# Patch embedding, rotary attention and top-two routing into gated expert layers

A Trainium2 kernel in raw Bass, and a series of changes to it. Each change is traced through the code, then its result is given.

PE forms the patch tokens, which join the text rows in `h_all`; 16 tiles of two images each then pass through a software pipeline of six peeled iterations, a `Fori` loop of two trips with four iterations each, and seven tail iterations. PE, ACT, DVE and Pool share the attention and routing stages through PSUM banks and small SBUF buffers. For each tile Pool issues two indirect DMAs that scatter `rows` into the DRAM tensor `slots` at the indices in `slot`, each adding 16 to `s_disp`. SP then loads 480 rows per expert, the engines run the gated expert, and Pool adds the weighted rows into `out` with accumulating indirect DMAs. Order between the engines comes from semaphores, and many of the thresholds are computed from the iteration or expert number.

## The inputs

The reference program's inputs, by name, type and shape:

~~~text
x: float32 [32, 64, 64, 3]
txt: float32 [32, 32, 192]
L0_tok_W: float32 [768, 192]
L0_tok_b: float32 [192]
L0_tok_pos_emb: float32 [16, 192]
L0_attn_Wq: float32 [192, 192]
L0_attn_bq: float32 [192]
L0_attn_Wk: float32 [192, 192]
L0_attn_bk: float32 [192]
L0_attn_Wv: float32 [192, 192]
L0_attn_bv: float32 [192]
L0_attn_Wo: float32 [192, 192]
L0_attn_bo: float32 [192]
L0_ffn_gate_w: float32 [8, 192]
L0_ffn_w13: float32 [8, 1024, 192]
L0_ffn_w2: float32 [8, 192, 512]
L0_ffn_norm_w: float32 [8, 192]
~~~

## The kernel

This version passes the check below. Parts that the changes do not touch are left out, as marked.

~~~python
from contextlib import ExitStack
import numpy as np
import concourse.bass as bass
from concourse import mybir
F32 = mybir.dt.float32
BF16 = mybir.dt.bfloat16
U32 = mybir.dt.uint32
ALU = mybir.AluOpType
ACT = mybir.ActivationFunctionType
AX = mybir.AxisListType
P = 128
B, IMG, PATCH, CH = 32, 64, 16, 3
NPATCH = (IMG // PATCH) ** 2
PDIM = PATCH * PATCH * CH
PK = PDIM // P
NTXT = 32
S = NPATCH + NTXT
D = 192
D0, D1 = P, D - P
HEADS, HD = 12, 16
HG = HEADS // 4
NT = B // 2
HALF = 64
N = B * S
E, H = 8, 512
MH = H // P
CAP = -(-5 * 2 * N // (4 * E))
CC, CR = 4, CAP // 4
ROW = D + E + 2
W_COL, ID_COL, RMS_COL = D, D + E, D + E + 1
SPP = E * CAP // P
FAR = 1.0e5
LN_EPS, RMS_EPS = 1e-5, 1e-6
assert CAP == 480 and N == 1536
def shape_constants():
    c = {}
    half = D // 2
    inv = (1.0 / np.float32(10000.0) ** (np.arange(half, dtype=np.float32) * np.float32(2.0) / np.float32(D))).astype(np.float32)
    ang = (np.arange(S, dtype=np.float32)[:, None] * inv[None, :]).astype(np.float32)
    cos, sin = np.cos(ang), np.sin(ang)
# ... lines 41 to 51 left out
    c["mask"] = np.tile(mask, (1, HEADS))
    live = np.zeros(P, bool)
    live[:S] = live[HALF:HALF + S] = True
    experts = np.tile(np.arange(E, dtype=np.float32), (P, 1))
    gap = np.where(live, 0.0, FAR).astype(np.float32)[:, None]
    ids = np.full((P, NT), FAR, np.float32)
    for t in range(NT):
        ids[0:S, t] = (2 * t) * S + np.arange(S)
        ids[HALF:HALF + S, t] = (2 * t + 1) * S + np.arange(S)
    power = np.full((P, NT), -0.5, np.float32)
    power = np.concatenate([power, np.full((P, 2), RMS_EPS / 4, np.float32)], axis=1)
    spare = (N + np.arange(E * CAP) % CAP).reshape(P, SPP).astype(np.float32)
# ... lines 64 to 69 left out
EXP0, GAP0, POW0 = 0, E, E + 1
EPS0 = POW0 + NT
IDS0 = EPS0 + 2
SPARE0 = IDS0 + NT
SMALL = SPARE0 + SPP
PEEL = 6
STEPS = {"B": 1, "C": 1, "R1": 3, "R2": 8}
def build(nc, patches, txt, posb, tokb, tokw, wqkv, wo, gate, w13, w2, normw,
          rope, mask, small, order, ident, out):
    slots = nc.dram_tensor("slots", (E * CAP, ROW), F32, kind="Internal").ap()
    fused = nc.dram_tensor("patch_tokens", (B * NPATCH, D), F32, kind="Internal").ap()
    with ExitStack() as ctx:
        def sb(name, shape, dt=F32):
            return ctx.enter_context(nc.sbuf_tensor(name, shape, dt))
        def sem(name):
            return ctx.enter_context(nc.semaphore(name))
# ... lines 86 to 100 left out
        gate_sb = sb("gate_sb", [P, 2, E])
        zero_sb = sb("zero_sb", [P, SPP, ROW])
        h_all = sb("h_all", [P, NT, D])
        stats = sb("stats", [P, NT, 6])
        mv = sb("mv", [P, NT, 2])
        ve1 = sb("ve1", [P, NT])
        rstd1 = sb("rstd1", [P, NT])
        xn = sb("xn", [P, D])
        xT0 = sb("xT0", [P, 2, 2, HALF])
# ... lines 110 to 143 left out
        posk = sb("posk", [P, 2, 2, E])
        pk = sb("pk", [P, 4])
        base = sb("base", [P, 4])
        over = sb("over", [P, 4])
        gapd = sb("gapd", [P, 2])
        ratio = sb("ratio", [P, 2])
        total = sb("total", [P, 2])
        wts = sb("wts", [P, 2, 2])
        wk = sb("wk", [P, 2, 2, E])
        slot = sb("slot", [P, 4], U32)
        w13a_sb = sb("w13a_sb", [P, 2, 2 * H])
        w13b_sb = sb("w13b_sb", [D1, 2, 2 * H])
        w2_sb = sb("w2_sb", [P, 2, MH, D])
        nw0_sb = sb("nw0_sb", [P, E])
        nw1_sb = sb("nw1_sb", [D1, E])
        zs = sb("zs", [CR, 2, CC, ROW])
        zn = sb("zn", [CR, CC, D])
        z0 = sb("z0", [P, 2, CAP])
        z1 = sb("z1", [D1, 2, CAP])
        sg = sb("sg", [P, 2, CAP])
        hT = sb("hT", [P, MH, CAP])
        yx = sb("yx", [CR, CC, D])
        yw = sb("yw", [CR, CC, D])
        tok = sb("tok", [CR, 2, CC], U32)
        bank = [ctx.enter_context(nc.psum_tensor(f"bank{i}", [P, 512], F32)) for i in range(8)]
        s_patch = sem("patch_in"); s_tokw = sem("tokw_in"); s_posb = sem("posb_in")
        s_const = sem("const_in"); s_wqkv = sem("wqkv_in"); s_wo = sem("wo_in")
        s_txt = sem("txt_in"); s_slots0 = sem("slots_cleared"); s_ptok_out = sem("patch_tokens_out")
        s_ptok_in = sem("patch_tokens_in"); s_h_out = sem("h_out")
        s_zero = sem("zero_ready"); s_gaps = sem("gaps_ready"); s_ones = sem("ones_ready")
        s_pe_tok = sem("patch_product"); s_posum = sem("pos_bias_sum"); s_ptok = sem("patch_tokens_ready")
        s_order = sem("order_bf16"); s_stat = sem("stats_ready"); s_rstd1 = sem("rstd1_ready")
        s_pre = sem("vector_pre_step")
        s_xn = sem("xn_ready"); s_xt = sem("xn_turned"); s_xT = sem("xT_ready")
        s_qkv = sem("qkv_product"); s_rope = sem("rope_parts"); s_qk = sem("qk_ready")
        s_v = sem("v_ready"); s_qkt = sem("qk_turned"); s_qkT = sem("qkT_ready")
        sA = sem("vector_step_A")
        s_sc = sem("scores"); s_sh = sem("scores_shifted"); s_exp = sem("exp_ready")
        s_pt = sem("probs_turned"); s_pT = sem("pT_ready"); sB = sem("vector_step_B")
        s_scread = sem("scores_read")
        s_pv = sem("values_product"); s_att = sem("attention_ready"); s_ot = sem("attention_turned")
        s_oT = sem("oT_ready"); s_proj = sem("projection"); s_var2 = sem("variance2_ready")
        s_rstd2 = sem("rstd2_ready"); s_x2 = sem("x2_ready"); sC = sem("vector_step_C")
        s_res = sem("residual_added"); s_st2 = sem("statistics2"); s_mv2 = sem("mean_variance2")
        s_x2t = sem("x2_turned"); s_x2T = sem("x2T_ready"); s_ssq = sem("square_sum")
        s_ms = sem("mean_square"); s_rms = sem("rms_ready"); s_gate = sem("logits")
        s_lg = sem("logits_copied"); s_top = sem("logits_sorted"); s_choice = sem("choice_ready")
        s_chosen = sem("chosen_ready"); s_diff = sem("logit_gap"); s_ratio = sem("ratio_ready")
        s_hots = sem("hots_ready"); s_pos = sem("positions"); s_slot = sem("slot_ready")
        s_disp = sem("dispatched"); sR1 = sem("vector_step_R1")
        sR2 = sem("vector_step_R2"); s_rowx = sem("row_x_ready")
        s_w = [sem("expert_weights_even"), sem("expert_weights_odd")]; s_nw = sem("norm_w_in")
        s_zs = [sem("slots_in_even"), sem("slots_in_odd")]
        s_zn = sem("z_scaled"); s_zt = sem("z_turned"); s_z = sem("z_ready")
        s_up = sem("up_product"); s_silu = sem("silu_ready"); s_hT = sem("hidden_ready")
        s_down = sem("down_product"); s_yx = sem("y_plus_x"); s_yw = sem("y_weighted")
        s_tok = sem("token_index"); s_add = sem("added")
        block = ctx.enter_context(nc.Block())
        def pipeline(eng, iteration):
            def stages(i):
                return ([0 <= i - k < NT for k in range(5)]
                        + [i % 2 == 1 and 5 <= i <= NT + 3, i % 2 == 0 and 6 <= i <= NT + 4])
            for i in range(PEEL):
                iteration(i, i // 2, i, i % 4, *stages(i))
            with eng.Fori(PEEL // 4, NT // 4 - 1) as turn:
                for k in range(PEEL, PEEL + 4):
                    iteration(turn * 4 + (k - 4), turn * 2 + (k // 2 - 2), PEEL, k % 4, *stages(k))
            for i in range(NT - 2, NT + 5):
                iteration(i, i // 2, i, i % 4, *stages(i))
        @block.sync
        def _(sp):
            sp.dma_start(patch_sb[:, 0:3, :], patches[:, 0:3, :]).then_inc(s_patch, 16)
            sp.dma_start(tokw_sb[:, :, :], tokw).then_inc(s_tokw, 16)
            sp.dma_start(patch_sb[:, 3:6, :], patches[:, 3:6, :]).then_inc(s_patch, 16)
            sp.dma_start(posb_sb[:, :], posb).then_inc(s_posb, 16)
            sp.dma_start(tokb_sb[:, :], tokb).then_inc(s_posb, 16)
            sp.dma_start(ident_sb[:, :], ident).then_inc(s_const, 16)
            sp.wait_ge(s_gaps, 1)
            tx = txt.rearrange("(t two) s d -> two s t d", two=2)
            for two in range(2):
                at = two * HALF + NPATCH
                sp.dma_start(h_all[at:at + NTXT, :, :], tx[two]).then_inc(s_txt, 16)
            sp.dma_start(rope_sb[:, :, :], rope.rearrange("p (a b) -> p a b", a=2)).then_inc(s_const, 16)
            sp.dma_start(mask_sb[:, :, :], mask.rearrange("p (a b) -> p a b", a=HEADS)).then_inc(s_const, 16)
            sp.dma_start(small_sb[:, :], small).then_inc(s_const, 16)
            sp.dma_start(orderf_sb[:, :], order).then_inc(s_const, 16)
            sp.dma_start(wqkv0_sb[:, :], wqkv[0:P, :]).then_inc(s_wqkv, 16)
            sp.dma_start(wqkv1_sb[:, :], wqkv[P:D + 1, :]).then_inc(s_wqkv, 16)
            sp.dma_start(wo0_sb[:, :], wo[0:P, :]).then_inc(s_wo, 16)
            sp.dma_start(wo1_sb[:, :], wo[P:D + 1, :]).then_inc(s_wo, 16)
            sp.dma_start(gate_sb[:, 0, :], gate[0:P, :]).then_inc(s_wo, 16)
            sp.dma_start(gate_sb[0:D1, 1, :], gate[P:D, :]).then_inc(s_wo, 16)
            sp.wait_ge(s_ptok, 4)
            sp.dma_start(fused.rearrange("(g p) d -> p g d", p=P), ptok_sb[:, :, :]).then_inc(s_ptok_out, 16)
            sp.wait_ge(s_ptok_out, 16)
            fu = fused.rearrange("(t two s) d -> two s t d", two=2, s=NPATCH)
            for two in range(2):
                sp.dma_start(h_all[two * HALF:two * HALF + NPATCH, :, :], fu[two]).then_inc(s_ptok_in, 16)
            sp.wait_ge(s_zero, 1)
            sp.dma_start(slots.rearrange("(p r) c -> p r c", p=P), zero_sb[:, :, :]).then_inc(s_slots0, 16)
            sp.dma_start(out[N:N + CAP, :].rearrange("(c p) d -> p c d", p=CR),
                         zero_sb[0:CR, 0:CC, 0:D]).then_inc(s_h_out, 16)
            sp.dma_start(nw0_sb[:, :], normw[0:P, :]).then_inc(s_nw, 16)
            sp.dma_start(nw1_sb[:, :], normw[P:D, :]).then_inc(s_nw, 16)
            def load_weights(e, par):
                sp.dma_start(w13a_sb[:, par, :], w13[bass.ds(e * D, P), :]).then_inc(s_w[par], 16)
                sp.dma_start(w13b_sb[:, par, :], w13[bass.ds(e * D + P, D1), :]).then_inc(s_w[par], 16)
                sp.dma_start(w2_sb[:, par, :, :],
                             w2[bass.ds(e * H, H), :].rearrange("(m p) d -> p m d", p=P)).then_inc(s_w[par], 16)
            def load_slots(e, par):
                sp.dma_start(zs[:, par, :, :],
                             slots[bass.ds(e * CAP, CAP), :].rearrange("(c p) r -> p c r", p=CR)).then_inc(s_zs[par], 16)
            load_weights(0, 0)
            load_weights(1, 1)
            sp.wait_ge(s_x2, NT)
            ho = out[0:N, :].rearrange("(b s) d -> b s d", s=S).rearrange("(t two) s d -> two s t d", two=2)
            for two in range(2):
                sp.dma_start(ho[two], h_all[two * HALF:two * HALF + S, :, :]).then_inc(s_h_out, 16)
            sp.wait_ge(s_disp, 32 * NT)
            load_slots(0, 0)
            load_slots(1, 1)
            with sp.Fori(1, E // 2) as pair:
                for par in range(2):
                    e = pair * 2
                    sp.wait_ge(s_down, 2 * (e + (par - 1)))
                    load_weights(e + par, par)
                    sp.wait_ge(s_yw, CC * (e + (par - 1)))
                    sp.wait_ge(s_tok, e + (par - 1))
                    load_slots(e + par, par)
        @block.tensor
        def _(pe):
            pe.wait_ge(s_tokw, 16)
            pe.wait_ge(s_patch, 32)
            for g in range(4):
                for k in range(PK):
                    mm = pe.matmul(bank[g][:, 0:D], patch_sb[:, k, g * P:(g + 1) * P], tokw_sb[:, k, :],
                                   start=(k == 0), stop=(k == PK - 1))
                mm.then_inc(s_pe_tok, 1)
            pe.wait_ge(s_const, 16 * 5)
            pe.wait_ge(s_wqkv, 32)
            pe.wait_ge(s_wo, 64)
            pe.wait_ge(s_ones, 1)
            pe.wait_ge(s_ptok, 4)
            def iteration(i, half, i0, quad, a, b, c, d, m, r1, r2):
                par = quad % 2
                if a:
# ... lines 290 to 328 left out
                        pe.wait_ge(s_v, 4 * i)
                    for two in range(2):
                        o = bank[5][:, two * D:(two + 1) * D]
                        pe.matmul(o, x0[:, two * P:(two + 1) * P], wqkv0_sb[:, 2 * D:3 * D], start=True, stop=False)
                        mm = pe.matmul(o, x1[:, two * P:(two + 1) * P], wqkv1_sb[:, 2 * D:3 * D], start=False, stop=True)
                    mm.then_inc(s_qkv, 1)
                if d:
                    pe.wait_ge(s_x2, i - 2)
                    if i0 >= 4:
                        pe.wait_ge(s_lg, i - 3)
                    if i0 >= 6 and not par:
                        pe.wait_ge(sR2, STEPS["R2"] * (half - 3) + 2)
                    pe.transpose(bank[7][:, 0:P], x2[:, 1 - par, 0:D0], ident_sb[:, :])
                    pe.transpose(bank[7][0:D1, P:2 * P], x2[:, 1 - par, D0:D], ident_sb[:, :]).then_inc(s_x2t, 1)
                if b:
                    pe.wait_ge(s_exp, i)
                    for p in range(HEADS // 2):
                        mm = pe.transpose(bank[p // 3][:, (p % 3) * P:(p % 3 + 1) * P],
                                          pr[:, 2 * p:2 * p + 2, :].rearrange("p a b -> p (a b)"), ident_sb[:, :])
                        if p % 3 == 2:
                            mm.then_inc(s_pt, 1)
                if c:
                    pe.wait_ge(s_att, i - 1)
                    pe.transpose(bank[6][:, 0:P], att[:, 0:D0], ident_sb[:, :])
                    pe.transpose(bank[6][0:D1, P:2 * P], att[:, D0:D], ident_sb[:, :]).then_inc(s_ot, 1)
                if a:
                    pe.wait_ge(s_qk, i + 1)
                    for r in range(2):
                        for g in range(HG):
                            mm = pe.transpose(bank[2 + r][:, g * P:(g + 1) * P],
                                              qk[:, r, 4 * g:4 * g + 4, :].rearrange("p a b -> p (a b)"), ident_sb[:, :])
                        mm.then_inc(s_qkt, 1)
                if d:
                    pe.wait_ge(s_x2T, i - 2)
                elif r1:
                    pe.wait_ge(s_lg, i - 3)
                if r1:
                    pe.wait_ge(s_hots, half - 1)
                    p0 = 2 * P
                    pe.matmul(bank[7][:, p0:p0 + E], order_sb[:, 0:P], hots[:, 0, :], start=True, stop=True)
                    pe.matmul(bank[7][:, p0 + E:p0 + 2 * E], order_sb[:, 0:P], hots[:, 1, :], start=True, stop=False)
                    pe.matmul(bank[7][:, p0 + E:p0 + 2 * E], order_sb[:, P:2 * P], hots[:, 0, :], start=False, stop=True)
                    pe.matmul(bank[7][:, p0 + 2 * E:p0 + 3 * E], order_sb[:, P:2 * P], hots[:, 0, :], start=True, stop=False)
                    pe.matmul(bank[7][:, p0 + 2 * E:p0 + 3 * E], order_sb[:, P:2 * P], hots[:, 1, :],
                              start=False, stop=True).then_inc(s_pos, 1)
                if d:
                    pe.matmul(bank[7][:, 0:E], x2T0[:, :], gate_sb[:, 0, :], start=True, stop=False)
                    pe.matmul(bank[7][:, 0:E], x2T1[:, :], gate_sb[0:D1, 1, :], start=False, stop=True).then_inc(s_gate, 1)
                if c:
                    pe.wait_ge(s_oT, i - 1)
                    pe.matmul(bank[6][:, 0:D], oT0[:, :], wo0_sb[:, :], start=True, stop=False)
                    pe.matmul(bank[6][:, 0:D], oT1[:, :], wo1_sb[:, :], start=False, stop=True).then_inc(s_proj, 1)
            pipeline(pe, iteration)
            def turn(e, par):
                pe.wait_ge(s_zn, CC * (e + 1))
                for c in range(CC):
                    pe.transpose(bank[4][:, c * CR:(c + 1) * CR], zn[:, c, 0:D0], ident_sb[0:CR, 0:CR])
                    mm = pe.transpose(bank[5][0:D1, c * CR:(c + 1) * CR], zn[:, c, D0:D], ident_sb[0:CR, 0:CR])
                mm.then_inc(s_zt, 1)
# ... lines 388 to 412 left out
            expert(0, 0, 0, True)
            expert(1, 1, 1, True)
            with pe.Fori(1, E // 2 - 1) as pair:
                expert(pair * 2, 2, 0, True)
                expert(pair * 2 + 1, 3, 1, True)
            expert(E - 2, E - 2, 0, True)
            expert(E - 1, E - 1, 1, False)
        @block.scalar
        def _(act):
            act.wait_ge(s_ones, 1)
            def iteration(i, half, i0, quad, a, b, c, d, m, r1, r2):
                par = quad % 2
                if a:
                    act.wait_ge(s_xt, i + 1)
                    if i0 >= 1:
                        act.wait_ge(s_qkv, i)
                    for n, xT, at in ((P, xT0, 0), (D1, xT1, P)):
                        turned = bank[4][0:n, at:at + P].rearrange("p (a c) -> p a c", a=2)
                        ins = act.copy(xT[0:n, :, :, :], turned.unsqueeze(2).to_broadcast([n, 2, 2, HALF]))
                    ins.then_inc(s_xT, 1)
                if d:
                    act.wait_ge(s_x2, i - 2)
                    if i0 >= 5:
                        act.wait_ge(s_ms, i - 4)
                    act.activation(squares[:, :], x2[:, 1 - par, :], ACT.Square, scale=D ** -0.5,
                                   accum_out=ssq[:, 1 - par:2 - par]).then_inc(s_ssq, 1)
                    if i0 >= 6:
                        act.wait_ge(s_disp, 32 * (i - 6))
                    act.copy(rows[:, (quad + 1) % 4, 0:D],
                             x2[:, 1 - par, :]).then_inc(s_rowx, 1)
                if r1:
                    act.wait_ge(s_diff, half - 1)
                    if i0 >= 6:
                        act.wait_ge(sR2, STEPS["R2"] * (half - 2))
                    act.activation(ratio[:, :], gapd[:, :], ACT.Exp).then_inc(s_ratio, 1)
                if b:
                    act.wait_ge(s_sh, i)
                    if i0 >= 2:
                        act.wait_ge(s_pt, 2 * (i - 1))
                    act.activation(pr[:, :, 0:S], sm[:, :].rearrange("p (h k) -> p h k", k=S), ACT.Exp).then_inc(s_exp, 1)
                if a:
                    act.wait_ge(s_qkv, i + 1)
                    if i0 >= 2:
                        act.wait_ge(s_pv, i - 1)
                    for two in range(2):
                        for odd in range(2):
                            lo = odd * HALF
                            act.copy(vbd[lo:lo + HALF, par, two, :, odd, 0:HD],
                                     bank[5][lo:lo + HALF, two * D:(two + 1) * D].rearrange(
                                         "p (a b d) -> p a b d", b=2, d=HD)[:, :, odd, :]).then_inc(s_v, 1)
                if b:
                    for r in range(2):
                        act.wait_ge(s_pt, 2 * (i - 1) + r + 1)
                        if r == 0 and i0 >= 3:
                            act.wait_ge(s_pv, i - 2)
# ... lines 468 to 491 left out
            def prepare(e, e0, par):
                act.wait_ge(s_zt, e + 1)
                if e0 >= 2:
                    act.wait_ge(s_up, MH * (e - 1))
                idx = e
                act.mul(z0[:, par, :], bank[4][:, 0:CAP], nw0_sb[:, bass.ds(idx, 1)]).then_inc(s_z, 1)
                act.mul(z1[:, par, :], bank[5][0:D1, 0:CAP], nw1_sb[:, bass.ds(idx, 1)]).then_inc(s_z, 1)
# ... lines 499 to 521 left out
        def _(dve):
            dve.memset(zero_sb[:, :, :], 0.0).then_inc(s_pre, 1)
            dve.wait_ge(s_pre, 1)
            dve.memset(xT1[D1:D1 + 1, :, :, :], 1.0)
# ... lines 526 to 540 left out
            dve.wait_ge(s_const, 16 * 5)
            dve.tensor_copy(zero_sb[:, :, ID_COL], small_sb[:, SPARE0:SPARE0 + SPP]).then_inc(s_zero, 1)
            dve.tensor_copy(order_sb[:, :], orderf_sb[:, :]).then_inc(s_order, 1)
            dve.wait_ge(s_gaps, 1)
            dve.wait_ge(s_txt, 32)
            dve.wait_ge(s_ptok_in, 32)
            for t in range(NT):
                ins = dve.bn_stats(stats[:, t, :], h_all[:, t, :])
            ins.then_inc(s_pre, 1)
            dve.wait_ge(s_pre, 3)
            for t in range(NT):
                ins = dve.bn_aggr(mv[:, t, :], stats[:, t, :])
            ins.then_inc(s_pre, 1)
# ... lines 554 to 556 left out
            def norm1(t, t0):
                if t0 >= 1:
                    dve.wait_ge(s_xt, t)
                dve.tensor_scalar(xn[:, :], h_all[:, bass.ds(t, 1), :].rearrange("p a d -> p (a d)"),
                                  mv[:, bass.ds(t, 1), 0], rstd1[:, bass.ds(t, 1)],
                                  ALU.subtract, ALU.mult).then_inc(s_xn, 1)
            def steps(sem_, name, t):
                k = [0]
                def link(ins, wait=True):
                    k[0] += 1
                    ins.then_inc(sem_, 1)
                    if wait:
                        dve.wait_ge(sem_, STEPS[name] * t + k[0])
                def done():
                    assert k[0] == STEPS[name], (name, k[0])
                return link, done
            norm1(0, 0)
            def iteration(i, half, i0, quad, a, b, c, d, m, r1, r2):
# ... lines 575 to 596 left out
                if r1:
                    link, done = steps(sR1, "R1", half - 2)
                    dve.tensor_tensor(gapd[:, :], top[:, :, 1], top[:, :, 0], ALU.subtract).then_inc(s_diff, 1)
                    ex = small_sb[:, EXP0:EXP0 + E].unsqueeze(1).to_broadcast([P, 4, E])
                    link(dve.tensor_tensor(hot[:, :, :, :].rearrange("p a b e -> p (a b) e"), ex,
                                           chosen[:, :].unsqueeze(2).to_broadcast([P, 4, E]), ALU.is_equal))
                    dve.tensor_tensor(hots[:, :, :], hot[:, :, 0, :], hot[:, :, 1, :], ALU.add).then_inc(s_hots, 1)
                    link(dve.tensor_scalar(base[:, :], chosen[:, :], float(CAP), small_sb[:, GAP0:GAP0 + 1],
                                           ALU.mult, ALU.add), wait=False)
                    link(dve.tensor_copy(over[:, :], chosen[:, :]), wait=False)
                    done()
                if r2:
                    link, done = steps(sR2, "R2", half - 3)
                    dve.wait_ge(s_pos, half - 2)
                    p0 = 2 * P
                    link(dve.tensor_tensor(pos[:, :, :], bank[7][:, p0:p0 + 2 * E].rearrange("p (a e) -> p a e", a=2),
                                           count[:, :].unsqueeze(1).to_broadcast([P, 2, E]), ALU.add))
                    link(dve.tensor_tensor(count[:, :], bank[7][:, p0 + 2 * E:p0 + 3 * E], count[:, :], ALU.add), wait=False)
                    dve.tensor_tensor(posk[:, :, :, :], hot[:, :, :, :],
                                      pos[:, :, :].unsqueeze(2).to_broadcast([P, 2, 2, E]), ALU.mult)
                    dve.wait_ge(s_ratio, half - 2)
                    link(dve.tensor_scalar(total[:, :], ratio[:, :], 1.0, None, ALU.add))
                    link(dve.tensor_reduce(pk[:, :], posk[:, :, :, :].rearrange("p a b e -> p (a b) e"), AX.X, ALU.add),
                         wait=False)
                    link(dve.reciprocal(wts[:, :, 0], total[:, :]))
                    link(dve.tensor_tensor(base[:, :], base[:, :], pk[:, :], ALU.add), wait=False)
                    dve.tensor_tensor(wts[:, :, 1], wts[:, :, 0], ratio[:, :], ALU.mult)
                    link(dve.tensor_scalar(over[:, :], pk[:, :], float(CAP), FAR, ALU.is_ge, ALU.mult))
                    if i0 >= 6:
                        dve.wait_ge(s_disp, 64 * (half - 3))
                    dve.tensor_tensor(slot[:, :],
                                      over[:, :], base[:, :], ALU.add)
                    link(dve.tensor_tensor(wk[:, :, :, :], hot[:, :, :, :],
                                           wts[:, :, :].unsqueeze(3).to_broadcast([P, 2, 2, E]), ALU.mult))
                    dve.tensor_tensor(rows[:, (quad + 2) % 4:(quad + 2) % 4 + 2, W_COL:W_COL + E], wk[:, :, 0, :], wk[:, :, 1, :],
                                      ALU.add).then_inc(s_slot, 1)
                    done()
                if b:
                    link, done = steps(sB, "B", i - 1)
                    dve.wait_ge(s_sc, i)
                    if i0 >= 2:
                        dve.wait_ge(s_exp, i - 1)
                    dve.tensor_tensor(sm[:, 0:8 * S], bank[0][:, 0:8 * S],
                                      mask_sb[:, 0:8, :].rearrange("p a b -> p (a b)"), ALU.add)
                    dve.tensor_tensor(sm[:, 8 * S:12 * S], bank[1][:, 0:4 * S],
                                      mask_sb[:, 8:12, :].rearrange("p a b -> p (a b)"), ALU.add).then_inc(s_scread, 1)
                    dve.wait_ge(s_scread, i)
                    sm3 = sm[:, :].rearrange("p (h k) -> p h k", k=S)
                    link(dve.tensor_reduce(mx[:, :], sm3, AX.X, ALU.max))
                    dve.tensor_tensor(sm3, sm3, mx[:, :].unsqueeze(2).to_broadcast([P, HEADS, S]),
                                      ALU.subtract).then_inc(s_sh, 1)
                    done()
                if a:
                    dve.wait_ge(s_qkv, i + 1)
                    if i0 >= 1:
                        dve.wait_ge(s_qk, i)
                    q2 = bank[4][:, 0:2 * D]
# ... lines 654 to 659 left out
                if c:
# ... lines 661 to 666 left out
                    dve.tensor_tensor(att[:, :].rearrange("p (h d) -> p h d", h=HEADS), o4[:, :, 0:HD],
                                      rden[:, :].unsqueeze(2).to_broadcast([P, HEADS, HD]),
                                      ALU.mult).then_inc(s_att, 1)
                if a and i0 + 1 < NT:
                    norm1(i + 1, i0 + 1)
                if c:
# ... lines 673 to 687 left out
            def scale(e, e0, par):
                dve.wait_ge(s_zs[par], 8 * (e - par) + 16)
                if e0 >= 1:
                    dve.wait_ge(s_zt, e)
                if e0 >= 2:
                    dve.wait_ge(s_add, 64 * (e - 1))
                dve.tensor_copy(tok[:, par, :], zs[:, par, :, ID_COL]).then_inc(s_tok, 1)
                for c in range(CC):
                    dve.tensor_scalar(zn[:, c, :], zs[:, par, c, 0:D], zs[:, par, c, RMS_COL:RMS_COL + 1],
                                      None, ALU.mult).then_inc(s_zn, 1)
            def expert(e, e0, par, more):
                if more:
                    scale(e + 1, e0 + 1, 1 - par)
                for m in range(MH):
                    dve.wait_ge(s_silu, MH * e + m + 1)
                    if e0 >= 1 and m == 0:
                        dve.wait_ge(s_down, 2 * e)
                    dve.tensor_tensor(hT[:, m, :], sg[:, m % 2, :], bank[2 * (m % 2) + 1][:, 0:CAP],
                                      ALU.mult).then_inc(s_hT, 1)
                for r in range(2):
                    dve.wait_ge(s_down, 2 * e + r + 1)
                    if e0 >= 1 and r == 0:
                        dve.wait_ge(s_yw, CC * e)
                    dve.tensor_tensor(yx[:, 2 * r:2 * r + 2, :],
                                      bank[6 + r][0:CR, 0:2 * D].rearrange("p (a d) -> p a d", a=2),
                                      zs[:, par, 2 * r:2 * r + 2, 0:D], ALU.add).then_inc(s_yx, 1)
            scale(0, 0, 0)
            expert(0, 0, 0, True)
            expert(1, 1, 1, True)
            with dve.Fori(1, E // 2 - 1) as pair:
                expert(pair * 2, 2, 0, True)
                expert(pair * 2 + 1, 3, 1, True)
            expert(E - 2, E - 2, 0, True)
            expert(E - 1, E - 1, 1, False)
        @block.gpsimd
        def _(pool):
            pool.memset(h_all[32:64, :, :], 0.0)
            pool.memset(h_all[96:P, :, :], 0.0).then_inc(s_gaps, 1)
            pool.wait_ge(s_const, 16 * 5)
            pool.wait_ge(s_stat, 1)
            pool.tensor_tensor(rstd1[:, :], ve1[:, :], small_sb[:, POW0:POW0 + NT], ALU.pow).then_inc(s_rstd1, 1)
            pool.wait_ge(s_slots0, 16)
            def iteration(i, half, i0, quad, a, b, c, d, m, r1, r2):
                par = quad % 2
                if d:
                    q = 1 - par
                    pool.wait_ge(s_ssq, i - 2)
                    pool.tensor_tensor(ms[:, q:q + 1], ssq[:, q:q + 1], small_sb[:, EPS0:EPS0 + 1],
                                       ALU.add).then_inc(s_ms, 1)
                    pool.wait_ge(s_ms, i - 2)
                    if i0 >= 6:
                        pool.wait_ge(s_disp, 32 * (i - 6))
                        pool.wait_ge(s_ms, i - 2)
                    r = (quad + 1) % 4
                    pool.tensor_copy(rows[:, r, ID_COL:ID_COL + 1], small_sb[:, bass.ds(i + (IDS0 - 3), 1)])
                    pool.tensor_tensor(rows[:, r, RMS_COL:RMS_COL + 1], ms[:, q:q + 1],
                                       small_sb[:, POW0:POW0 + 1], ALU.pow).then_inc(s_rms, 1)
                if a:
                    pool.wait_ge(s_rope, i + 1)
                    if i0 >= 1:
                        pool.wait_ge(s_qkt, 2 * i)
                    if i0 == PEEL:
                        pool.wait_ge(s_hots, half - 2)
                        pool.wait_ge(s_rowx, i - 5)
                    pool.tensor_tensor(qk[:, :, :, 0:HD].rearrange("p a h d -> p (a h) d"),
                                       rc[:, :].rearrange("p (h d) -> p h d", d=HD),
                                       rs[:, :].rearrange("p (h d) -> p h d", d=HD), ALU.add).then_inc(s_qk, 1)
                for t, q in ([(i - 6, par)] if i0 >= 6 else []) + ([(i - 5, 1)] if i0 == NT + 4 else []):
                    pool.wait_ge(s_ones, 1)
                    pool.wait_ge(s_slot, half - 2)
                    pool.wait_ge(s_rms, t + 1)
                    pool.wait_ge(s_rowx, t + 1)
                    for k in range(2):
                        pool.indirect_dma_start(
                            out=slots, out_offset=bass.IndirectOffsetOnAxis(
                                ap=slot[:, 2 * q + k:2 * q + k + 1], axis=0),
                            in_=rows[:, (quad + 2 + (q - par)) % 4, :], in_offset=None,
                            bounds_check=E * CAP - 1, oob_is_err=False).then_inc(s_disp, 16)
                if c:
                    pool.wait_ge(s_var2, i - 1)
                    if i0 >= 3:
                        pool.wait_ge(s_x2, i - 2)
                    pool.tensor_tensor(rstd2[:, :], ve2[:, :], small_sb[:, POW0:POW0 + 1],
                                       ALU.pow).then_inc(s_rstd2, 1)
            pipeline(pool, iteration)
            pool.wait_ge(s_h_out, 48)
            for e in range(E):
                pool.wait_ge(s_tok, e + 1)
                if e >= 1:
                    pool.wait_ge(s_add, 64 * e)
                for c in range(CC):
                    pool.wait_ge(s_yw, CC * e + c + 1)
                    pool.indirect_dma_start(
                        out=out, out_offset=bass.IndirectOffsetOnAxis(ap=tok[:, e % 2, c:c + 1], axis=0),
                        in_=yw[:, c, :], in_offset=None,
                        bounds_check=N + CAP - 1, oob_is_err=True, compute_op=ALU.add).then_inc(s_add, 16)
            pool.wait_ge(s_add, 64 * E)
_INS = ["patches", "txt", "posb", "tokb", "tokw", "wqkv", "wo", "gate", "w13", "w2", "normw",
        "rope", "mask", "small", "order", "ident"]
def kernel(x, txt, L0_tok_W, L0_tok_b, L0_tok_pos_emb, L0_attn_Wq, L0_attn_bq, L0_attn_Wk, L0_attn_bk,
# ... lines 788 to 794 left out
    arrays = {
        "patches": flat.transpose(1, 0, 2),
        "txt": a["txt"],
        "posb": np.tile(a["L0_tok_pos_emb"], (P // NPATCH, 1)),
        "tokb": np.tile(a["L0_tok_b"][None, :], (P, 1)),
# ... lines 800 to 812 left out
    for name in _INS:
        arr = np.ascontiguousarray(arrays[name])
        feeds[f"in_{name}"] = arr
        args.append(nc.dram_tensor(f"in_{name}", arr.shape, mybir.dt.from_np(arr.dtype), kind="ExternalInput").ap())
    args.append(nc.dram_tensor("out_rows", (N + CAP, D), F32, kind="ExternalOutput").ap())
# ... lines 818 to 821 left out
~~~

## The check

Each version is built for the chip and then run in the instruction-level simulator with its race detector on. The run must end, and the outputs must be finite and agree with the reference within bounds. A version can fail by a data race (a PSUM bank conflict among them), a semaphore race, a deadlock, NaN or inf, wrong values, a read of memory that it has not written, or a refusal by the build. The simulator fills memory that was never written with NaN and refuses most reads of bytes that still belong to an earlier tile.

## Change 1, to the kernel above

This one passes the check and is taken as given; some later changes start from it.

~~~diff
--- before.py
+++ after.py
@@ -190,7 +190,7 @@
         s_lg = sem("logits_copied"); s_top = sem("logits_sorted"); s_choice = sem("choice_ready")
         s_chosen = sem("chosen_ready"); s_diff = sem("logit_gap"); s_ratio = sem("ratio_ready")
         s_hots = sem("hots_ready"); s_pos = sem("positions"); s_slot = sem("slot_ready")
-        s_disp = sem("dispatched"); sR1 = sem("vector_step_R1")
+        s_disp = sem("slots_written"); sR1 = sem("vector_step_R1")
         sR2 = sem("vector_step_R2"); s_rowx = sem("row_x_ready")
         s_w = [sem("expert_weights_even"), sem("expert_weights_odd")]; s_nw = sem("norm_w_in")
         s_zs = [sem("slots_in_even"), sem("slots_in_odd")]
~~~

## Change 2, on top of change 1

~~~diff
--- before.py
+++ after.py
@@ -168,7 +168,7 @@
         bank = [ctx.enter_context(nc.psum_tensor(f"bank{i}", [P, 512], F32)) for i in range(8)]
         s_patch = sem("patch_in"); s_tokw = sem("tokw_in"); s_posb = sem("posb_in")
         s_const = sem("const_in"); s_wqkv = sem("wqkv_in"); s_wo = sem("wo_in")
-        s_txt = sem("txt_in"); s_slots0 = sem("slots_cleared"); s_ptok_out = sem("patch_tokens_out")
+        s_txt = sem("txt_in"); s_ptok_out = sem("patch_tokens_out")
         s_ptok_in = sem("patch_tokens_in"); s_h_out = sem("h_out")
         s_zero = sem("zero_ready"); s_gaps = sem("gaps_ready"); s_ones = sem("ones_ready")
         s_pe_tok = sem("patch_product"); s_posum = sem("pos_bias_sum"); s_ptok = sem("patch_tokens_ready")
@@ -240,7 +240,6 @@
             for two in range(2):
                 sp.dma_start(h_all[two * HALF:two * HALF + NPATCH, :, :], fu[two]).then_inc(s_ptok_in, 16)
             sp.wait_ge(s_zero, 1)
-            sp.dma_start(slots.rearrange("(p r) c -> p r c", p=P), zero_sb[:, :, :]).then_inc(s_slots0, 16)
             sp.dma_start(out[N:N + CAP, :].rearrange("(c p) d -> p c d", p=CR),
                          zero_sb[0:CR, 0:CC, 0:D]).then_inc(s_h_out, 16)
             sp.dma_start(nw0_sb[:, :], normw[0:P, :]).then_inc(s_nw, 16)
@@ -259,7 +258,7 @@
             ho = out[0:N, :].rearrange("(b s) d -> b s d", s=S).rearrange("(t two) s d -> two s t d", two=2)
             for two in range(2):
                 sp.dma_start(ho[two], h_all[two * HALF:two * HALF + S, :, :]).then_inc(s_h_out, 16)
-            sp.wait_ge(s_disp, 32 * NT)
+            sp.wait_ge(s_disp, 32 * NT + 16)
             load_slots(0, 0)
             load_slots(1, 1)
             with sp.Fori(1, E // 2) as pair:
@@ -437,7 +436,7 @@
                     act.activation(squares[:, :], x2[:, 1 - par, :], ACT.Square, scale=D ** -0.5,
                                    accum_out=ssq[:, 1 - par:2 - par]).then_inc(s_ssq, 1)
                     if i0 >= 6:
-                        act.wait_ge(s_disp, 32 * (i - 6))
+                        act.wait_ge(s_disp, 32 * (i - 6) + 16)
                     act.copy(rows[:, (quad + 1) % 4, 0:D],
                              x2[:, 1 - par, :]).then_inc(s_rowx, 1)
                 if r1:
@@ -723,10 +722,11 @@
         def _(pool):
             pool.memset(h_all[32:64, :, :], 0.0)
             pool.memset(h_all[96:P, :, :], 0.0).then_inc(s_gaps, 1)
+            pool.wait_ge(s_zero, 1)
+            pool.dma_start(slots.rearrange("(p r) c -> p r c", p=P), zero_sb[:, :, :]).then_inc(s_disp, 16)
             pool.wait_ge(s_const, 16 * 5)
             pool.wait_ge(s_stat, 1)
             pool.tensor_tensor(rstd1[:, :], ve1[:, :], small_sb[:, POW0:POW0 + NT], ALU.pow).then_inc(s_rstd1, 1)
-            pool.wait_ge(s_slots0, 16)
             def iteration(i, half, i0, quad, a, b, c, d, m, r1, r2):
                 par = quad % 2
                 if d:
@@ -736,7 +736,7 @@
                                        ALU.add).then_inc(s_ms, 1)
                     pool.wait_ge(s_ms, i - 2)
                     if i0 >= 6:
-                        pool.wait_ge(s_disp, 32 * (i - 6))
+                        pool.wait_ge(s_disp, 32 * (i - 6) + 16)
                         pool.wait_ge(s_ms, i - 2)
                     r = (quad + 1) % 4
                     pool.tensor_copy(rows[:, r, ID_COL:ID_COL + 1], small_sb[:, bass.ds(i + (IDS0 - 3), 1)])
@@ -752,6 +752,8 @@
                     pool.tensor_tensor(qk[:, :, :, 0:HD].rearrange("p a h d -> p (a h) d"),
                                        rc[:, :].rearrange("p (h d) -> p h d", d=HD),
                                        rs[:, :].rearrange("p (h d) -> p h d", d=HD), ALU.add).then_inc(s_qk, 1)
+                if i0 == PEEL:
+                    pool.wait_ge(s_disp, 16)
                 for t, q in ([(i - 6, par)] if i0 >= 6 else []) + ([(i - 5, 1)] if i0 == NT + 4 else []):
                     pool.wait_ge(s_ones, 1)
                     pool.wait_ge(s_slot, half - 2)
~~~

The fill of `slots` moves from SP to Pool and counts on `s_disp`, `s_slots0` goes, and the `s_disp` waits of SP, ACT and Pool rise by 16. Two things are to be checked: whether DVE's `s_disp` wait of `64 * (half - 3)` proves the scatters reading `slot` finished before its rewrite, and whether Pool's wait at `i0 == PEEL` orders the fill before the first scatter.

`s_disp` now counts 16 for the fill, 48 after tile 0's two scatters, 64 after one scatter of tile 1 and 80 after both. Tile 1 is scattered at `i` = 7 from `slot` columns 2 and 3. At `i` = 8, with `half` = 4, DVE executes `dve.wait_ge(s_disp, 64 * (half - 3))`, which asks for 64, and its next instruction rewrites all four columns of `slot`. Pool issues the two scatters of a tile with no wait between them. The Trainium skill's page "DMA: Bandwidth & Descriptors" warns that two DMAs in flight on one semaphore fill each other's count. So 64 can stand with only one of tile 1's scatters complete, or with neither, and the threshold does not prove that `slot` is free.

At `i0 == PEEL`, Pool's `pool.wait_ge(s_disp, 16)` stands before the scatter loop. Until the first scatter, the fill is the only source of `s_disp`, so 16 is its full count. The fill is ordered; DVE's wait is not tied to a single scatter, and `slot` can be overwritten under a running one.

Verdict: it fails with a semaphore race.

Result: the version failed with a semaphore race.

~~~text
SemaphoreRace: DVE (I-2713) waits for semaphore $164 slots_written >= 64, which can be met by Pool (I-3461) (incremented it to 64) and also by Pool (I-3464) (incremented it to 80): on hardware the wait may pass after either.
~~~

## Change 3, on top of change 1

~~~diff
--- before.py
+++ after.py
@@ -168,7 +168,7 @@
         bank = [ctx.enter_context(nc.psum_tensor(f"bank{i}", [P, 512], F32)) for i in range(8)]
         s_patch = sem("patch_in"); s_tokw = sem("tokw_in"); s_posb = sem("posb_in")
         s_const = sem("const_in"); s_wqkv = sem("wqkv_in"); s_wo = sem("wo_in")
-        s_txt = sem("txt_in"); s_slots0 = sem("slots_cleared"); s_ptok_out = sem("patch_tokens_out")
+        s_txt = sem("txt_in"); s_ptok_out = sem("patch_tokens_out")
         s_ptok_in = sem("patch_tokens_in"); s_h_out = sem("h_out")
         s_zero = sem("zero_ready"); s_gaps = sem("gaps_ready"); s_ones = sem("ones_ready")
         s_pe_tok = sem("patch_product"); s_posum = sem("pos_bias_sum"); s_ptok = sem("patch_tokens_ready")
@@ -240,7 +240,6 @@
             for two in range(2):
                 sp.dma_start(h_all[two * HALF:two * HALF + NPATCH, :, :], fu[two]).then_inc(s_ptok_in, 16)
             sp.wait_ge(s_zero, 1)
-            sp.dma_start(slots.rearrange("(p r) c -> p r c", p=P), zero_sb[:, :, :]).then_inc(s_slots0, 16)
             sp.dma_start(out[N:N + CAP, :].rearrange("(c p) d -> p c d", p=CR),
                          zero_sb[0:CR, 0:CC, 0:D]).then_inc(s_h_out, 16)
             sp.dma_start(nw0_sb[:, :], normw[0:P, :]).then_inc(s_nw, 16)
@@ -259,7 +258,7 @@
             ho = out[0:N, :].rearrange("(b s) d -> b s d", s=S).rearrange("(t two) s d -> two s t d", two=2)
             for two in range(2):
                 sp.dma_start(ho[two], h_all[two * HALF:two * HALF + S, :, :]).then_inc(s_h_out, 16)
-            sp.wait_ge(s_disp, 32 * NT)
+            sp.wait_ge(s_disp, 32 * NT + 16)
             load_slots(0, 0)
             load_slots(1, 1)
             with sp.Fori(1, E // 2) as pair:
@@ -623,7 +622,7 @@
                     dve.tensor_tensor(wts[:, :, 1], wts[:, :, 0], ratio[:, :], ALU.mult)
                     link(dve.tensor_scalar(over[:, :], pk[:, :], float(CAP), FAR, ALU.is_ge, ALU.mult))
                     if i0 >= 6:
-                        dve.wait_ge(s_disp, 64 * (half - 3))
+                        dve.wait_ge(s_disp, 64 * (half - 3) + 16)
                     dve.tensor_tensor(slot[:, :],
                                       over[:, :], base[:, :], ALU.add)
                     link(dve.tensor_tensor(wk[:, :, :, :], hot[:, :, :, :],
@@ -723,10 +722,11 @@
         def _(pool):
             pool.memset(h_all[32:64, :, :], 0.0)
             pool.memset(h_all[96:P, :, :], 0.0).then_inc(s_gaps, 1)
+            pool.wait_ge(s_zero, 1)
+            pool.dma_start(slots.rearrange("(p r) c -> p r c", p=P), zero_sb[:, :, :]).then_inc(s_disp, 16)
             pool.wait_ge(s_const, 16 * 5)
             pool.wait_ge(s_stat, 1)
             pool.tensor_tensor(rstd1[:, :], ve1[:, :], small_sb[:, POW0:POW0 + NT], ALU.pow).then_inc(s_rstd1, 1)
-            pool.wait_ge(s_slots0, 16)
             def iteration(i, half, i0, quad, a, b, c, d, m, r1, r2):
                 par = quad % 2
                 if d:
@@ -736,7 +736,7 @@
                                        ALU.add).then_inc(s_ms, 1)
                     pool.wait_ge(s_ms, i - 2)
                     if i0 >= 6:
-                        pool.wait_ge(s_disp, 32 * (i - 6))
+                        pool.wait_ge(s_disp, 32 * (i - 6) + 16)
                         pool.wait_ge(s_ms, i - 2)
                     r = (quad + 1) % 4
                     pool.tensor_copy(rows[:, r, ID_COL:ID_COL + 1], small_sb[:, bass.ds(i + (IDS0 - 3), 1)])
@@ -752,6 +752,8 @@
                     pool.tensor_tensor(qk[:, :, :, 0:HD].rearrange("p a h d -> p (a h) d"),
                                        rc[:, :].rearrange("p (h d) -> p h d", d=HD),
                                        rs[:, :].rearrange("p (h d) -> p h d", d=HD), ALU.add).then_inc(s_qk, 1)
+                if i0 == PEEL:
+                    pool.wait_ge(s_disp, 16)
                 for t, q in ([(i - 6, par)] if i0 >= 6 else []) + ([(i - 5, 1)] if i0 == NT + 4 else []):
                     pool.wait_ge(s_ones, 1)
                     pool.wait_ge(s_slot, half - 2)
~~~

The fill of `slots` moves from SP to Pool and counts on `s_disp`, `s_slots0` goes, and the `s_disp` waits of SP, DVE and Pool rise by 16. Two things are to be checked: whether ACT's `s_disp` wait of `32 * (i - 6)` proves the scatters reading `rows` finished before `act.copy` overwrites it, and whether Pool's `i0 == PEEL` wait orders the fill before the first scatter.

ACT's copy at iteration `i` writes `rows[:, (quad + 1) % 4, 0:D]`. At `i` = 7, `quad` is 3, so entry 0 is written. Tile 0 was scattered at `i` = 6 from `rows[:, (quad + 2 + (q - par)) % 4, :]` with `quad` = 2, which is also entry 0. The count on `s_disp` is 16 from the fill, 32 after one scatter of tile 0 and 48 after both. ACT's `act.wait_ge(s_disp, 32 * (i - 6))` asks for 32 there.

Pool issues the pair from `for k in range(2)` with no wait between, so 32 can be met while one of them is still reading entry 0, and equally after both. Pool's own wait of 48 holds back Pool, not ACT's copy. ACT's copy can replace tile 0's data with tile 4's under a running scatter.

Pool's `pool.wait_ge(s_disp, 16)` at `i0 == PEEL` precedes the scatter loop. Nothing but the fill has raised `s_disp` by then, so the fill is complete before the first scatter. The fault lies in ACT's threshold, 16 short.

Verdict: it fails with a semaphore race.

Result: the version failed with a semaphore race.

~~~text
SemaphoreRace: Activation (I-1666) waits for semaphore $164 slots_written >= 32, which can be met by Pool (I-3413) (incremented it to 32) and also by Pool (I-3416) (incremented it to 48): on hardware the wait may pass after either.
~~~

## Change 4, on top of change 1

~~~diff
--- before.py
+++ after.py
@@ -168,7 +168,7 @@
         bank = [ctx.enter_context(nc.psum_tensor(f"bank{i}", [P, 512], F32)) for i in range(8)]
         s_patch = sem("patch_in"); s_tokw = sem("tokw_in"); s_posb = sem("posb_in")
         s_const = sem("const_in"); s_wqkv = sem("wqkv_in"); s_wo = sem("wo_in")
-        s_txt = sem("txt_in"); s_slots0 = sem("slots_cleared"); s_ptok_out = sem("patch_tokens_out")
+        s_txt = sem("txt_in"); s_ptok_out = sem("patch_tokens_out")
         s_ptok_in = sem("patch_tokens_in"); s_h_out = sem("h_out")
         s_zero = sem("zero_ready"); s_gaps = sem("gaps_ready"); s_ones = sem("ones_ready")
         s_pe_tok = sem("patch_product"); s_posum = sem("pos_bias_sum"); s_ptok = sem("patch_tokens_ready")
@@ -240,7 +240,6 @@
             for two in range(2):
                 sp.dma_start(h_all[two * HALF:two * HALF + NPATCH, :, :], fu[two]).then_inc(s_ptok_in, 16)
             sp.wait_ge(s_zero, 1)
-            sp.dma_start(slots.rearrange("(p r) c -> p r c", p=P), zero_sb[:, :, :]).then_inc(s_slots0, 16)
             sp.dma_start(out[N:N + CAP, :].rearrange("(c p) d -> p c d", p=CR),
                          zero_sb[0:CR, 0:CC, 0:D]).then_inc(s_h_out, 16)
             sp.dma_start(nw0_sb[:, :], normw[0:P, :]).then_inc(s_nw, 16)
@@ -259,7 +258,7 @@
             ho = out[0:N, :].rearrange("(b s) d -> b s d", s=S).rearrange("(t two) s d -> two s t d", two=2)
             for two in range(2):
                 sp.dma_start(ho[two], h_all[two * HALF:two * HALF + S, :, :]).then_inc(s_h_out, 16)
-            sp.wait_ge(s_disp, 32 * NT)
+            sp.wait_ge(s_disp, 32 * NT + 16)
             load_slots(0, 0)
             load_slots(1, 1)
             with sp.Fori(1, E // 2) as pair:
@@ -437,7 +436,7 @@
                     act.activation(squares[:, :], x2[:, 1 - par, :], ACT.Square, scale=D ** -0.5,
                                    accum_out=ssq[:, 1 - par:2 - par]).then_inc(s_ssq, 1)
                     if i0 >= 6:
-                        act.wait_ge(s_disp, 32 * (i - 6))
+                        act.wait_ge(s_disp, 32 * (i - 6) + 16)
                     act.copy(rows[:, (quad + 1) % 4, 0:D],
                              x2[:, 1 - par, :]).then_inc(s_rowx, 1)
                 if r1:
@@ -623,7 +622,7 @@
                     dve.tensor_tensor(wts[:, :, 1], wts[:, :, 0], ratio[:, :], ALU.mult)
                     link(dve.tensor_scalar(over[:, :], pk[:, :], float(CAP), FAR, ALU.is_ge, ALU.mult))
                     if i0 >= 6:
-                        dve.wait_ge(s_disp, 64 * (half - 3))
+                        dve.wait_ge(s_disp, 64 * (half - 3) + 16)
                     dve.tensor_tensor(slot[:, :],
                                       over[:, :], base[:, :], ALU.add)
                     link(dve.tensor_tensor(wk[:, :, :, :], hot[:, :, :, :],
@@ -723,10 +722,11 @@
         def _(pool):
             pool.memset(h_all[32:64, :, :], 0.0)
             pool.memset(h_all[96:P, :, :], 0.0).then_inc(s_gaps, 1)
+            pool.wait_ge(s_zero, 1)
+            pool.dma_start(slots.rearrange("(p r) c -> p r c", p=P), zero_sb[:, :, :]).then_inc(s_disp, 16)
             pool.wait_ge(s_const, 16 * 5)
             pool.wait_ge(s_stat, 1)
             pool.tensor_tensor(rstd1[:, :], ve1[:, :], small_sb[:, POW0:POW0 + NT], ALU.pow).then_inc(s_rstd1, 1)
-            pool.wait_ge(s_slots0, 16)
             def iteration(i, half, i0, quad, a, b, c, d, m, r1, r2):
                 par = quad % 2
                 if d:
@@ -736,7 +736,7 @@
                                        ALU.add).then_inc(s_ms, 1)
                     pool.wait_ge(s_ms, i - 2)
                     if i0 >= 6:
-                        pool.wait_ge(s_disp, 32 * (i - 6))
+                        pool.wait_ge(s_disp, 32 * (i - 6) + 16)
                         pool.wait_ge(s_ms, i - 2)
                     r = (quad + 1) % 4
                     pool.tensor_copy(rows[:, r, ID_COL:ID_COL + 1], small_sb[:, bass.ds(i + (IDS0 - 3), 1)])
@@ -752,6 +752,8 @@
                     pool.tensor_tensor(qk[:, :, :, 0:HD].rearrange("p a h d -> p (a h) d"),
                                        rc[:, :].rearrange("p (h d) -> p h d", d=HD),
                                        rs[:, :].rearrange("p (h d) -> p h d", d=HD), ALU.add).then_inc(s_qk, 1)
+                if i0 == PEEL:
+                    pool.wait_ge(s_disp, 16)
                 for t, q in ([(i - 6, par)] if i0 >= 6 else []) + ([(i - 5, 1)] if i0 == NT + 4 else []):
                     pool.wait_ge(s_ones, 1)
                     pool.wait_ge(s_slot, half - 2)
~~~

The fill of `slots` moves from SP to Pool and counts on `s_disp`, `s_slots0` goes, and the `s_disp` waits of SP, ACT, DVE and Pool rise by 16. Two things are to be checked: whether Pool's `s_disp` wait at `i0 == PEEL` proves the fill landed before the first scatter, and whether every raised threshold proves the scatters reading `rows` and `slot` finished before reuse.

Pool issues the fill after `pool.wait_ge(s_zero, 1)`, which DVE raises once `zero_sb` is complete, and the fill adds 16 to `s_disp`. The first scatter comes at `i` = 6. Before it, in Pool's program, stands `pool.wait_ge(s_disp, 16)`, and no other instruction has raised `s_disp`. The Trainium skill's page "DMA: Bandwidth & Descriptors" states that the full 16 means all data landed, so the fill precedes every scatter.

ACT at iteration `i` overwrites the `rows` entry of tile `i - 7`. Tiles 0 to `i - 7` make `2 * (i - 6)` scatters, so fill plus scatters is `32 * (i - 6) + 16`, the threshold. Pool passes the same threshold before issuing tile `i - 6`, so no later scatter can supply part of that count. DVE's `64 * (half - 3) + 16` equals this sum for even `i`; the next tile needs `s_slot` at `half - 2`, raised after DVE's wait. At `i` = 20 it is 464, the fill plus 14 tiles. SP waits for 528, the fill plus 32 scatters. Each raised threshold is met only when the fill and all of those scatters have finished.

Verdict: it passes the check.

Result: the version passed the check.

## Change 5, to the kernel above

~~~diff
--- before.py
+++ after.py
@@ -437,7 +437,7 @@
                     act.activation(squares[:, :], x2[:, 1 - par, :], ACT.Square, scale=D ** -0.5,
                                    accum_out=ssq[:, 1 - par:2 - par]).then_inc(s_ssq, 1)
                     if i0 >= 6:
-                        act.wait_ge(s_disp, 32 * (i - 6))
+                        act.wait_ge(s_disp, 32 * (i - 6) + 16)
                     act.copy(rows[:, (quad + 1) % 4, 0:D],
                              x2[:, 1 - par, :]).then_inc(s_rowx, 1)
                 if r1:
~~~

ACT's wait on `s_disp` before its copy into `rows` rises by 16, while the increments of `s_disp` stay the same. Two things are to be checked: whether Pool can issue the first scatter of tile `i - 6` without anything that ACT does after this wait, and whether the new threshold proves both scatters of tile `i - 7` have finished reading the `rows` entry being overwritten.

At `i` = 6 ACT now asks for 16 on `s_disp`. Tile 0's scatters wait for `s_slot` 1, `s_rms` 1 and `s_rowx` 1. ACT made three `s_rowx` increments at `i` = 3 to 5, and `s_slot` needs `s_ratio` 1, which ACT raised at `i` = 5. Pool's `s_ssq` wait needs 4, raised by ACT's Square just above the new threshold. The printed waits ask for nothing ACT does afterwards, so nothing shown holds the first scatter back.

Tile `i - 7` and all earlier tiles total `32 * (i - 6)`. Pool waits for that value before issuing tile `i - 6`, so any count beyond it implies that tile `i - 7` is finished; the `rows` entry is safe and a chip would not be harmed.

The extra 16, however, falls inside tile `i - 6`'s pair. `for k in range(2)` issues both scatters with no wait between, and each adds 16 as its DMA engines finish. At `i` = 6 the value 16 can therefore be met after one scatter or after the other, so the wait identifies no single event: a semaphore race.

Verdict: it fails with a semaphore race.

Result: the version failed with a semaphore race.

~~~text
SemaphoreRace: Activation (I-1608) waits for semaphore $165 dispatched >= 16, which can be met by Pool (I-3414) (incremented it to 16) and also by Pool (I-3417) (incremented it to 32): on hardware the wait may pass after either.
~~~

## Change 6, to the kernel above

~~~diff
--- before.py
+++ after.py
@@ -353,6 +353,8 @@
                     pe.transpose(bank[6][0:D1, P:2 * P], att[:, D0:D], ident_sb[:, :]).then_inc(s_ot, 1)
                 if a:
                     pe.wait_ge(s_qk, i + 1)
+                    if b:
+                        pe.wait_ge(s_scread, i)
                     for r in range(2):
                         for g in range(HG):
                             mm = pe.transpose(bank[2 + r][:, g * P:(g + 1) * P],
~~~

PE gains a wait for `s_scread` to reach `i`, when `b` holds, between its `s_qk` wait and the transposes of `qk` into `bank[2]` and `bank[3]`. Two things are to be checked: whether DVE can make the `i`-th `s_scread` increment without anything PE issues after this wait, and whether the threshold `i` matches the increments in the peeled iterations and in the `Fori` loop.

DVE's `b` block raises `s_scread` once per iteration, after waiting for `s_sc` at `i` and, from `i` = 2 on, `s_exp` at `i - 1`. It then executes `dve.wait_ge(s_scread, i)` before the subtract that raises `s_sh`. ACT's Exp waits for `s_sh` at `i` and then raises `s_exp`. Earlier in the same PE iteration, PE's own `b` block executes `pe.wait_ge(s_exp, i)`. That count is reached only after the `i`-th `s_sh`, hence after the `i`-th `s_scread`. So when PE arrives at the new wait the count is already there, and nothing PE issues later is needed.

`b` holds for `i` = 1 to 16 and DVE adds 1 each time, so iteration `i` makes the `i`-th increment. `a` holds for 0 to 15, so the wait runs for 1 to 15. The peeled part covers 1 to 5, the tail 14 and 15. In the loop `i` is `turn * 4 + (k - 4)` with `turn` 1 and 2 and `k` 6 to 9, giving 6 to 13. The threshold equals the increments in every form, so the added wait blocks nothing.

Verdict: it passes the check.

Result: the version passed the check.
